# A change to a kernel

A Trainium2 kernel in raw Bass. Each change is traced through the code before it is run; then its result is given, and at the end why.

## The inputs

From the reference program:

~~~python
kernel_name = 'mk_xattn_seq_d2_seqx_r4_8b6be6'
~~~

The reference program's inputs, by name, type and shape:

~~~text
x: float32 [2, 512, 512]
ctx_1024: float32 [2, 1024, 256]
pos_1xS: int32 [1, 512]
mask_BxS_ik0: int32 [2, 512]
L0_xattn_ln_in_w: float32 [512]
L0_xattn_ln_post_attn_w: float32 [512]
L0_xattn_ln_post_cross_w: float32 [512]
L0_xattn_v_qkv: float32 [512, 1536]
L0_xattn_l_qkv: float32 [512, 1536]
L0_xattn_v_dense: float32 [512, 512]
L0_xattn_l_dense: float32 [512, 512]
L0_xattn_cq_w: float32 [512, 256]
L0_xattn_ckv_w: float32 [256, 512]
L0_xattn_cdense_w: float32 [256, 512]
L0_xattn_v_gate: float32 [512, 1376]
L0_xattn_v_up: float32 [512, 1376]
L0_xattn_v_down: float32 [1376, 512]
L0_xattn_l_gate: float32 [512, 1376]
L0_xattn_l_up: float32 [512, 1376]
L0_xattn_l_down: float32 [1376, 512]
L1_xattn_W_mem: float32 [512, 256]
L1_xattn_W_gate: float32 [512, 1024]
L1_xattn_b_gate: float32 [512]
L1_xattn_norm_w: float32 [512]
~~~

## The kernel

This version passes the check below. Parts that the changes do not touch are left out, as marked.

~~~python
import numpy as np
import concourse.bass as bass
from concourse import mybir
from contextlib import ExitStack
F32 = mybir.dt.float32
F32R = mybir.dt.float32r
BF16 = mybir.dt.bfloat16
I32 = mybir.dt.int32
U32 = mybir.dt.uint32
ALU = mybir.AluOpType
ACT = mybir.ActivationFunctionType
AX = mybir.AxisListType.X
P = 128
B, L, H = 2, 512, 512
T = B * L // P
TB = L // P
KH = H // P
NH = 16
HD = H // NH
C = 256
KC = C // P
CHD = C // NH
# ... lines 23 to 26 left out
NEG = -1e30
PAIRS = NH // 2
UNITS = B * PAIRS
SLOTS = 6
ONES = 96
GROUPS = (0, 64)
CROWS = 3 * CHD
CSTEPS = 2 * TB
FS = [384, 384, 384, 224]
NORMS = ["in", "cross", "mlp"]
# ... lines 37 to 50 left out
    a = np.outer(np.arange(L, dtype=np.float32), inv).astype(np.float32)
    return np.concatenate([np.cos(a), np.sin(a), -np.sin(a)], axis=1).astype(np.float32)
# ... lines 53 to 60 stand in the diff
        todo = []
        def at_end(what, since):
            u, r = divmod(since, TB)
# ... lines 64 to 66 left out
        v = y - values_lag
        if x < n:
            todo.append(("scores", x // TB, x % TB))
# ... lines 70 to 77 stand in the diff
        if v >= 4 and r == TB - 1 and u < UNITS and u % PAIRS == PAIRS - 1:
            todo.append(("context", u // PAIRS, 0))
        steps.append(todo)
    return steps
def cross_attention_steps():
    lead = CSTEPS + 5
    n = UNITS * CSTEPS
    steps = []
    for x in range(n + lead + 4):
        todo = []
        y = x - lead
        def at(what, since, arg=0):
# ... lines 90 to 111 left out
def xattn_kernel(nc, x, ctx_in, pos, tt, ln_in_w, ln_attn_w, ln_cross_w, v_qkv, l_qkv, v_dense, l_dense,
# ... lines 113 to 119 left out
    qkv_w, dense_w = [l_qkv, v_qkv], [l_dense, v_dense]
    gate_w, up_w, down_w = [l_gate, v_gate], [l_up, v_up], [l_down, v_down]
    def scratch(name, shape, dt=F32):
        return nc.dram_tensor(name, shape, dt, kind="Internal").ap()
# ... lines 124 to 130 left out
    with ctx:
        def sem(name):
            return ctx.enter_context(nc.semaphore(name))
        base = (nc.sbuf_base + 31) // 32 * 32
        place = [base]
        def sb_at(name, shape, dt, offset):
            return nc.alloc_sbuf_tensor_at(name, shape, dt, offset=offset)
        def keep(name, shape, dt):
            words = int(np.prod(shape[1:])) * (2 if dt == BF16 else 4)
            t = sb_at(name, shape, dt, place[0])
            place[0] += (words + 31) // 32 * 32
            return t
# ... lines 143 to 147 left out
        actT_hi_at = place[0]
        actT_hi = keep("actT_hi", [P, KH, B * L], F32R)
# ... lines 150 to 158 stand in the diff
        pos_i = keep("pos_i", [P, TB], I32)
        is_v = keep("is_v", [P, T], F32)
        is_l = keep("is_l", [P, T], F32)
        vision_count = keep("vision_count", [1, T + 1], I32)
        eq_tmp = keep("eq_tmp", [P, T], F32)
# ... lines 164 to 171 stand in the diff
        xs = keep("xs", [P, 2, H], F32)
        stage_hi = keep("stage_hi", [P, 2, H], F32R)
        stage_lo = keep("stage_lo", [P, 2, H], F32R)
        KB = 1024
# ... lines 176 to 181 left out
        area_d = area(36 * KB)
# ... lines 183 to 200 left out
        w_raw = {c: sb_at(f"w_raw_{c}", [P, 2, KH, H], F32, raw_at[c]) for c in hi_at}
# ... lines 202 to 208 left out
        q_stacks, k_stacks, v_stacks = {}, {}, {}
        v_at = [area_c, area_c + 2 * KB, area_c + 4 * KB, area_c + 6 * KB, area_f, area_f + 2 * KB]
        for kind in ("self", "cross"):
# ... lines 212 to 218 stand in the diff
                  for i, (n, at) in enumerate(((8, area_b), (4, actT_hi_at + 8 * KB), (4, actT_lo_at + 8 * KB)))]
        heads_out = sb_at("heads_out", [P, TB, H], F32, area_c + 8 * KB)
        cheads_out = sb_at("cheads_out", [P, TB, C], F32, area_c + 8 * KB)
        cq_raw = sb_at("cq_raw", [P, KH, C], F32, area_e)
        cq_hi = sb_at("cq_hi", [P, KH, C], F32R, area_e + 4 * KB)
        cq_lo = sb_at("cq_lo", [P, KH, C], F32R, area_e + 8 * KB)
# ... lines 225 to 231 left out
        ff_raw = [sb_at(f"ff_raw{s}", [P, ff_words], F32, [area_e, area_a + 36 * KB][s]) for s in range(2)]
# ... lines 233 to 293 left out
        def wait_filled(eng, product):
            place_, n = filled_as[product]
            eng.wait_ge(bank_filled[place_], n + 1)
            return banks[place_]
        def wait_used(eng, *last_two):
            for product in last_two:
                wait_filled(eng, product)
        def free(ins, product):
            ins.then_inc(bank_freed[filled_as[product][0]], 1)
        def wait_emptied(eng, product):
            place_, n = filled_as[product]
            eng.wait_ge(bank_freed[place_], n + 1)
        consts_ready = sem("consts_ready")
# ... lines 307 to 313 left out
        raw_in = [sem(f"raw_in{i}") for i in range(3)]
        weights_ready = [sem(f"weights_ready{i}") for i in range(3)]
        high_copied = [sem(f"high_copied{i}") for i in range(3)]
        k_raw_in = [sem(f"k_raw_in{i}") for i in range(2 * KH)]
# ... lines 318 to 323 left out
        small_w_in = sem("small_w_in")
        small_w_ready = sem("small_w_ready")
        hi_done = sem("hi_done")
        stage_out = [sem(f"stage_out{i}") for i in range(2)]
        v_out = [sem(f"v_out{i}") for i in range(2)]
        squares_done = sem("squares_done")
# ... lines 330 to 333 left out
        stack_in = [sem(f"stack_in{i}") for i in range(SLOTS)]
        rows_in = [sem(f"rows_in{i}") for i in range(SLOTS)]
        parts_done = sem("parts_done")
        max_row_ready = sem("max_row_ready")
        values_done = sem("values_done")
# ... lines 339 to 344 stand in the diff
        pool_chain = sem("pool_chain")
# ... lines 346 to 364 left out
        stage_no = {k: i for i, k in enumerate(staged)}
        hi_no = {}
# ... lines 367 to 381 stand in the diff
        FF_ITEMS = [(e, f, t) for e, f in ff_cuts for t in FF_TILES[e]]
        FF_GROUPS = [range(0, len(FS) * T)]
# ... lines 384 to 390 left out
        cut_at = {}
        for c in ["k", "v", "q", "dense"] + ff_cuts:
# ... lines 393 to 399 stand in the diff
        def weight_pieces(cut):
            s = cut_at[cut][0]
            if isinstance(cut, str):
                return [(w_hi[cut][:, e, k, :], w_lo[cut][:, e, k, :], w_raw[cut][:, e, k, :])
                        for e in range(2) for k in range(KH)]
            fw = FS[cut[1]]
            a = KH * 2 * fw
            ends = [(P, 0, a // 2), (P, a // 2, a), (P, a, a + fw // P * H)]
            if fw % P:
                ends.append((fw % P, a + fw // P * H, a + (fw // P + 1) * H))
            return [(ff_hi[s][0:n, c0:c1], ff_lo[s][0:n, c0:c1], ff_raw[s][0:n, c0:c1]) for n, c0, c1 in ends]
        pieces, copies = [0, 0, 0], [0, 0, 0]
        split_count, copy_before = {}, {}
        for c in cut_at:
# ... lines 414 to 420 stand in the diff
            c, i = divmod(n, T)
            if c + 1 == len(ff_cuts) or len(group) == T - B:
# ... lines 423 to 427 left out
                now = [i - 2] if 2 <= i < 2 + number and n < group.stop else []
# ... lines 429 to 434 stand in the diff
        cross_steps = cross_attention_steps()
# ... lines 436 to 449 left out
        def free_skipped(eng, product):
            eng.sem_inc(bank_freed[filled_as[product][0]], 1)
# ... lines 452 to 455 left out
        def _(pe):
# ... lines 457 to 547 left out
            def attend_self():
                for todo in self_steps:
                    for what, u, r in todo:
                        slot, use = slot_of[("self", u)]
                        qs, ks, vs = q_stacks["self"][slot], k_stacks["self"][slot], v_stacks["self"][slot]
                        if what == "rot":
                            turn_rotated(*ROTATED[u - 2])
                        elif what == "scores":
                            if r == 0:
                                pe.wait_ge(stack_in[slot], stack_full[("self", u)])
                                if u < SLOTS:
                                    pe.wait_ge(stack_set, slot + 1)
                            for n in (2 * r, 2 * r + 1):
                                j, i = divmod(n, TB)
# ... lines 562 to 594 stand in the diff
                                               probs[:, n % 4, j, r * P:L], start=(r == 0), stop=(r == TB - 1))
# ... lines 596 to 608 left out
            def turn_rows(kind, u, place_):
# ... lines 610 to 617 stand in the diff
                for i in range(TB):
                    product = (kind, "ctxT", b, i)
# ... lines 620 to 627 left out
            def attend_cross():
                for todo in cross_steps:
                    for what, u, r in todo:
                        slot, use = slot_of[("cross", u)]
                        qs, ks, vs = q_stacks["cross"][slot], k_stacks["cross"][slot], v_stacks["cross"][slot]
                        if what == "scores":
                            if r == 0:
                                pe.wait_ge(stack_in[slot], stack_full[("cross", u)])
# ... lines 636 to 638 left out
                            for h, g in enumerate(GROUPS):
                                mm = pe.matmul(acc[:, h, :], qs[g:g + CROWS, j, i * P:(i + 1) * P], ks[g:g + CROWS, j, :],
                                               start=True, stop=True)
# ... lines 642 to 648 stand in the diff
                                acc = claim(pe, product, turn_bank())
                                mm = pe.matmul(acc[:, :], ks[g:g + CROWS + 2, j, c * P:(c + 1) * P],
# ... lines 651 to 898 left out
        def _(act):
# ... lines 900 to 922 left out
            def copy_high(cut, i=None):
                s = cut_at[cut][0]
                for hi, lo, raw in weight_pieces(cut)[slice(None) if i is None else slice(i, i + 1)]:
                    act.activation(hi, raw, ACT.Copy).then_inc(high_copied[s], 1)
# ... lines 927 to 962 left out
            def evict(c, t):
                acc = wait_filled(act, ("qkv", c, t, 0))
                if c == "v":
                    if t >= 2:
                        act.wait_ge(v_out[t % 2], 16 * (t // 2))
                    else:
                        act.wait_ge(consts_ready, 4)
                    dst, src = v_tile[:, t % 2, :, 0:HD], acc[:, :].rearrange("p (h d) -> p h d", h=NH)
                else:
# ... lines 972 to 975 left out
                    dst, src = mixed[:, m % 2, :], acc[:, :]
                free(act.activation(dst, src, ACT.Copy, scale=is_l[:, t:t + 1]), ("qkv", c, t, 0))
            for c, t in SEQ:
# ... lines 979 to 988 left out
                if c == "q" and t == 0:
                    for i in range(KH, 2 * KH):
# ... lines 991 to 999 stand in the diff
                if v == UNITS:
# ... lines 1001 to 1019 stand in the diff
                    wait_filled(act, (kind, "PVT", u - 2))
                free(act.activation(pv_out[:, u % 2, :], acc[:, :], ACT.Copy), (kind, "PV", u))
            def attend_self():
                scale = 1.0 / np.sqrt(HD)
                for todo in self_steps:
                    for what, u, r in todo:
                        if what == "rot":
                            staged_hi(("rotT", *ROTATED[u - 2]))
                        elif what == "max_rows":
                            rows_of_maxima("self", u)
                        elif what == "probs":
                            n = u * TB + r
                            if n >= 4:
                                lu, lr = divmod(n - 4, TB)
                                if lr == 3:
                                    wait_filled(act, ("self", "PV", lu))
                                else:
                                    act.wait_ge(values_done, 3 * lu + lr + 1)
                            for j in range(2):
# ... lines 1039 to 1044 stand in the diff
                            for i in range(TB):
                                act_hi(("self", "ctxT", u, i), u * TB + i, KH)
            def attend_cross():
                scale = 1.0 / np.sqrt(CHD)
                for todo in cross_steps:
# ... lines 1050 to 1055 stand in the diff
                                act.wait_ge(quads_done, (TB - 1) * (u - 1) + c + 1)
                            elif u >= 1:
# ... lines 1058 to 1068 left out
            for n in range(T + 3):
                if 2 <= n < T + 2:
                    act_hi(("actT", "cross", n - 2), n - 2)
                if n < T:
                    squares("cross", n, ("dense", n, 1))
                if n in CQ_STEPS:
# ... lines 1075 to 1082 stand in the diff
            for n in range(T + 3):
                if n >= 3:
# ... lines 1085 to 1088 left out
            def feed_forward(group):
                for n in range(group.start, group.stop + 1):
                    if n < group.stop:
                        e, f, t = items[n]
                        acc = wait_filled(act, ("gu", e, f, t))
                        if n >= 2:
                            act.wait_ge(hid_done, n - 1)
                        def silu():
                            act.activation(silu_g[:, n % 2, 0:FS[f]], acc[:, 0, 0:FS[f]], ACT.Silu).then_inc(silu_done, 1)
# ... lines 1098 to 1105 left out
                    if n > group.start:
                        e, f, t = items[n - 1]
                        product = ("hidT", e, f, t)
                        if n >= 3:
                            e0, f0, t0 = items[n - 3]
# ... lines 1111 to 1201 left out
        def _(dve):
            chain = [0]
            def link(ins):
                chain[0] += 1
                ins.then_inc(dve_chain, 1)
                dve.wait_ge(dve_chain, chain[0])
# ... lines 1208 to 1296 left out
            for c, t in SEQ:
# ... lines 1298 to 1303 left out
                src = acc[:, :].rearrange("p (h d) -> p h d", h=NH) if c == "v" else acc[:, :]
                with dve.If(vision[t] > 0):
                    ins = dve.scalar_tensor_tensor(out=dst, in0=src, scalar=masks[1][:, t:t + 1], in1=dst,
# ... lines 1307 to 1323 left out
                dve.tensor_tensor(by_cos[:, m % 2, :], by_cos[:, m % 2, :], by_sin[:, m % 2, :], ALU.add).then_inc(rotated, 1)
# ... lines 1325 to 1328 left out
            def parts_of_maxima(kind, u):
                v = u + (0 if kind == "self" else UNITS)
# ... lines 1331 to 1339 stand in the diff
                        if what == "rot":
                            staged_lo(("rotT", *ROTATED[u - 2]))
                        elif what == "scores":
                            for n in (2 * r, 2 * r + 1):
                                j, i = divmod(n, TB)
                                product = ("self", "S", u, j, i)
# ... lines 1346 to 1353 stand in the diff
                            parts_of_maxima("self", u)
                        elif what == "turn_back":
                            acc = wait_filled(dve, ("self", "PVT", u))
                            pair = u % PAIRS
                            if u == PAIRS:
                                for i in range(TB):
                                    wait_filled(dve, ("self", "ctxT", 0, i))
                            v4 = acc[:, :].rearrange("p (i j d) -> p i j d", i=TB, j=2)
                            link(dve.reciprocal(inv_den[:, u % 2, :, :], v4[:, :, :, HD]))
                            dst = heads_out[:, :, 2 * pair * HD:(2 * pair + 2) * HD].rearrange("p i (j d) -> p i j d", j=2)
                            ins = dve.tensor_tensor(dst, v4[:, :, :, 0:HD],
                                                    inv_den[:, u % 2, :, :].unsqueeze(3).to_broadcast([P, TB, 2, HD]), ALU.mult)
                            ins.then_inc(heads_done, 1)
                            dve.wait_ge(heads_done, u + 1)
                            dve.sem_inc(bank_freed[filled_as[("self", "PVT", u)][0]], 1)
                        elif what == "context":
                            for i in range(TB):
                                act_lo(("self", "ctxT", u, i), u * TB + i, KH)
            def attend_cross():
                for todo in cross_steps:
                    for what, u, r in todo:
                        if what == "scores":
                            j, i = divmod(r, TB)
                            product = ("cross", "S", u, j, i)
# ... lines 1378 to 1384 stand in the diff
                                wait_emptied(dve, ("cross", "S", u, 1, i))
                            parts_of_maxima("cross", u)
                        elif what == "turn_back":
# ... lines 1388 to 1394 left out
                            dst = cheads_out[:, :, 2 * pair * CHD:(2 * pair + 2) * CHD].rearrange("p i (j d) -> p i j d", j=2)
# ... lines 1396 to 1398 left out
                            dve.wait_ge(heads_done, UNITS + u + 1)
                            dve.sem_inc(bank_freed[filled_as[("cross", "PVT", u)][0]], 1)
# ... lines 1401 to 1406 stand in the diff
                if n < T:
                    for e in range(2):
                        add_expert(("dense", n, e), n, e)
                        wait_emptied(dve, ("dense", n, e))
                if 1 <= n <= T:
                    if n == 1:
                        wait_filled(dve, ("self", "PVT", UNITS - 1))
# ... lines 1414 to 1433 left out
            def feed_forward(group):
                for n in range(group.start, group.stop + 2):
# ... lines 1436 to 1453 left out
                        dve.sem_inc(bank_freed[filled_as[("gu", e, f, t)][0]], 1)
                    if group.start < n <= group.stop:
# ... lines 1456 to 1461 left out
                        def hid_lo():
                            ins = dve.tensor_tensor(hidT_lo[:, s, 0:full, :], tiles(acc, full),
# ... lines 1464 to 1523 left out
            for n in range(T + 3):
# ... lines 1525 to 1541 left out
                if 2 <= n < T + 2:
# ... lines 1543 to 1552 left out
                    ins = dve.scalar_tensor_tensor(out=stage0[:, :], in0=stage1[:, :], scalar=1.0,
# ... lines 1554 to 1578 left out
        def _(pool):
            chain = [0]
            def link(ins):
                chain[0] += 1
                ins.then_inc(pool_chain, 1)
                pool.wait_ge(pool_chain, chain[0])
            pool.memset(tt_next[:, :], 0).then_inc(next_zeroed, 1)
            link(pool.memset(ident[:, :], 0.0))
            pool.affine_select(out=ident[:, :], in_=ident[:, :], compare_op=ALU.not_equal, fill=1.0, base=0,
                               pattern=[[-1, P]], channel_multiplier=1).then_inc(consts_ready, 1)
            pool.memset(minus_half[:, :], -0.5).then_inc(consts_ready, 1)
            pool.wait_ge(consts_ready, 2)
            pool.memset(cv_tile[:, :, :, CHD:2 * CHD], 1.0).then_inc(consts_ready, 1)
            def split(hi, lo, raw, ready):
                link(pool.tensor_copy(hi, raw))
                pool.tensor_tensor(lo, raw, hi.bitcast(F32), ALU.subtract).then_inc(ready, 1)
            def take_rest(cut, some=None):
                s = cut_at[cut][0]
                for i, (hi, lo, raw) in enumerate(weight_pieces(cut)):
                    if some is not None and i not in some:
                        continue
                    pool.wait_ge(high_copied[s], copy_before[cut] + i + 1)
                    pool.tensor_tensor(lo, raw, hi.bitcast(F32), ALU.subtract).then_inc(weights_ready[s], 1)
            def norm_scale(stage, t):
                i = NORMS.index(stage)
                pool.wait_ge(squares_done, i * T + t + 1)
                link(pool.tensor_scalar(sum_sq[:, i, t:t + 1], sum_sq[:, i, t:t + 1], 1.0 / H, EPS, ALU.mult, ALU.add))
# ... lines 1606 to 1620 stand in the diff
            pool.wait_ge(pos_ready, 1)
# ... lines 1622 to 1626 left out
            pool.memset(v_tile[:, :, :, HD:64], 1.0).then_inc(consts_ready, 1)
            take_rest("k", range(KH, 2 * KH))
            def set_ones(slots):
                for s in slots:
                    pool.memset(raw32(k_stacks["self"][s][ONES:ONES + 2, :, :]), 1.0).then_inc(stack_set, 1)
                    pool.wait_ge(stack_set, s + 1)
            for c, t in SEQ:
# ... lines 1634 to 1638 left out
                wait_emptied(pool, ("qkv", c, t, 1))
# ... lines 1640 to 1652 left out
                if t == 0:
                    nxt = {"k": "q", "q": "v"}[c]
                    wait_weights(pool, nxt, KH)
                    take_rest(nxt, range(KH, 2 * KH))
# ... lines 1657 to 1683 stand in the diff
            wait_filled(pool, ("self", "ctxT", B - 1, TB - 1))
            split(cd_hi[:, :, :], cd_lo[:, :, :], cd_raw[:, :, :], small_w_ready)
            pool.wait_ge(raw_in[0], raw_count[ff_cuts[0]])
            wait_used(pool, ("dense", T - 1, 0), ("dense", T - 1, 1))
# ... lines 1688 to 1694 left out
            for t in range(T):
                pool.wait_ge(squares_done, 3 * T + t + 1)
# ... lines 1697 to 1699 left out
        def _(sp):
            def rows(w):
                return w.rearrange("(k p) n -> p k n", p=P)
# ... lines 1703 to 1792 left out
            for c, t in SEQ:
                if c == "v":
                    wait_emptied(sp, ("qkv", "v", t, 1))
                    sp.dma_start(v_scr[t * P:(t + 1) * P, :], v_tile[:, t % 2, :, :].rearrange("p h d -> p (h d)"))\
                        .then_inc(v_out[t % 2], 16)
                elif ROTATED.index((c, t)) >= 2:
                    store_rotated(*ROTATED[ROTATED.index((c, t)) - 2])
                if c == "v" and t in (TB, TB + 1):
                    if t == TB:
                        stored(("rotT", "q", TB - 1))
                        for i in range(2):
                            sp.wait_ge(v_out[i], 16 * (TB // 2))
                    load_self(t - TB)
            wait_used(sp, ("qkv", "q", T - 1, 0), ("qkv", "q", T - 1, 1))
            wait_used(sp, ("qkv", "v", T - 1, 0), ("qkv", "v", T - 1, 1))
# ... lines 1808 to 1826 stand in the diff
                    sp.dma_start(w_row[:, :], row_on_all(ln_cross_w)).then_inc(w_row_in, 16)
            sp.wait_ge(small_w_ready, 1)
            sp.dma_start(cd_raw[:, :, :], rows(cdense_w)).then_inc(small_w_in, 16)
# ... lines 1830 to 1833 left out
            for b in range(B):
                for m in range(KC):
                    d = cq_scr[m * PAIRS:(m + 1) * PAIRS, :, :, b * L:(b + 1) * L]
                    store_staged(("cqT", b, m), (d[:, 0], d[:, 1]), lambda a: a)
                stored(("cqT", b, KC - 1))
# ... lines 1839 to 1874 stand in the diff
            wait_filled(sp, ("actT", "mlp", T - 1))
# ... lines 1876 to 1894 left out
def kernel(**inputs):
# ... lines 1896 to 1901 left out
    for name in _INS:
        a = _np.ascontiguousarray(inputs[name])
        arrays[f"in_{name}_dram"] = a
        args.append(nc.dram_tensor(f"in_{name}_dram", a.shape, _mybir.dt.from_np(a.dtype), kind="ExternalInput").ap())
    for i, (shape, dtype) in enumerate(_OUTS):
        dt = _mybir.dt.from_np(_np.dtype(dtype))
        args.append(nc.dram_tensor(f"out_{i}_dram", shape, dt, kind="ExternalOutput").ap())
# ... lines 1909 to 1912 left out
~~~

## The check

Each version is built for the chip and then run in the instruction-level simulator with its race detector on. The run must end, and the outputs must be finite and agree with the reference within bounds. A version can fail by a data race, a semaphore race, a deadlock, NaN or inf, wrong values, a read of memory that it has not written, or a refusal by the build. The simulator fills memory that was never written with NaN and refuses most reads of bytes that still belong to an earlier tile.

## Change 1, to the kernel above

~~~diff
--- before.py
+++ after.py
@@ -53,8 +53,8 @@
 def raw32(ap):
     return ap.bitcast(F32)
 def self_attention_steps():
-    rows_lag, values_lag = 2, 1
-    lead = TB + 4
+    rows_lag, values_lag = 2, 2
+    lead = TB + 5
     n = UNITS * TB
     steps = []
     for x in range(lead + n + values_lag + 6):
@@ -70,8 +70,8 @@
         at_end("max_parts", x - 1)
         if 0 <= y < n:
             todo.append(("probs", y // TB, y % TB))
-        if 0 <= v < n:
-            todo.append(("values", v // TB, v % TB))
+        if 0 <= v < n and v % 2:
+            todo += [("values", v // TB, v % TB - 1), ("values", v // TB, v % TB)]
         at_end("max_rows", x - rows_lag)
         at_end("turn_back", v - 2)
         u, r = divmod(v - 4, TB)
@@ -150,9 +150,6 @@
         actT_lo_at = place[0]
         actT_lo = keep("actT_lo", [P, KH, B * L], F32R)
         ident = keep("ident", [P, P], F32)
-        ident_bf = keep("ident_bf", [P, P], BF16)
-        hide_s = keep("hide_s", [P, P], BF16)
-        hide_t = keep("hide_t", [P, P], BF16)
         w_row = keep("w_row", [P, H], F32)
         rot_at = place[0]
         rot = keep("rot", [P, TB, 3 * HD // 2], F32)
@@ -164,8 +161,8 @@
         sum_sq = keep("sum_sq", [P, 4, T], F32)
         rstd = keep("rstd", [P, 4, T], F32)
         minus_half = keep("minus_half", [P, 1], F32)
-        row_max = keep("row_max", [P, 2, TB, 2], F32)
-        max_parts = keep("max_parts", [P, 2, TB, 4], F32R)
+        row_max = keep("row_max", [P, 2, 2, TB], F32)
+        max_parts = keep("max_parts", [P, 2, 2, 2, TB], F32R)
         inv_den = keep("inv_den", [P, 2, TB, 2], F32)
         den = keep("den", [P, 2, T], F32)
         square_out = keep("square_out", [P, H], BF16)
@@ -212,7 +209,8 @@
             q_stacks[kind] = [sb_at(f"q_{kind}{s}", [P, 2, L], F32R, area_a + 8 * s * KB) for s in range(SLOTS)]
             k_stacks[kind] = [sb_at(f"k_{kind}{s}", [P, 2, L], F32R, area_a + (8 * s + 4) * KB) for s in range(SLOTS)]
             v_stacks[kind] = [sb_at(f"v_{kind}{s}", [P, 512], F32, v_at[s]) for s in range(SLOTS)]
-        self_rows = sb_at("self_rows", [P, 2, L], F32R, area_d + 32 * KB)
+        self_rows = sb_at("self_rows", [P, 2, P], F32R, area_d + 32 * KB)
+        hide = square_out
         probs = sb_at("probs", [P, 4, 2, L], F32, area_b)
         add_halves = sb_at("add_halves", [P, 2, 2 * CHD], F32, rot_at)
         cprobs = [sb_at(f"cprobs{i}", [P, n, L], F32, at)
@@ -339,6 +337,7 @@
         quads_done = sem("quads_done")
         halves_ready = sem("halves_ready")
         heads_done = sem("heads_done")
+        causal_done = sem("causal_done")
         stack_set = sem("stack_set")
         silu_done = sem("silu_done")
         hid_done = sem("hid_done")
@@ -367,15 +366,17 @@
         ff_cuts = [(e, f) for e in range(2) for f in range(len(FS))]
         FIRST_FREE = UNITS % SLOTS
         slot_of, slot_uses = {}, [0] * SLOTS
-        stack_loads = [0] * SLOTS
-        stack_full = {}
-        for kind, dmas in (("self", 7), ("cross", 9)):
+        stack_loads, row_loads = [0] * SLOTS, [0] * SLOTS
+        stack_full, rows_full = {}, {}
+        for kind, dmas, row_dmas in (("self", 7, 1), ("cross", 9, 2)):
             for u in range(UNITS):
                 s = (u + (FIRST_FREE if kind == "cross" else 0)) % SLOTS
                 slot_of[(kind, u)] = (s, slot_uses[s])
                 slot_uses[s] += 1
                 stack_loads[s] += 16 * dmas
                 stack_full[(kind, u)] = stack_loads[s]
+                row_loads[s] += 16 * row_dmas
+                rows_full[(kind, u)] = row_loads[s]
         EXPERT_PLACES = [(A0, A1), (H0, H1)]
         LATE_TURNS = [("in", t) for t in range(3, T)]
         FF_TILES = [list(range(T)), [b * TB + i for i in reversed(range(TB)) for b in range(B)]]
@@ -393,7 +394,7 @@
             s = {"k": 0, "v": 1, "q": 2, "dense": 0}.get(c, None) if isinstance(c, str) else ff_cuts.index(c) % 2
             cut_at[c] = (s, uses[s])
             uses[s] += 1
-        raw_count, loaded = {}, [16 * 2 * KH, 16 * 2]
+        raw_count, loaded = {}, [0, 16 * 2]
         for e, f in ff_cuts:
             loaded[cut_at[(e, f)][0]] += 16 * (4 if FS[f] % P else 3)
             raw_count[(e, f)] = loaded[cut_at[(e, f)][0]]
@@ -414,7 +415,7 @@
             s, n = cut_at[c][0], len(weight_pieces(c))
             pieces[s] += n
             split_count[c] = pieces[s]
-            if c not in ("dense", ff_cuts[0]):
+            if c != ff_cuts[0]:
                 copy_before[c] = copies[s]
                 copies[s] += n
         def split_pieces(group, n):
@@ -429,6 +430,23 @@
             return [(ff_cuts[c + 1], i) for i in now]
         def wait_weights(eng, cut, later=0):
             eng.wait_ge(weights_ready[cut_at[cut][0]], split_count[cut] - later)
+        def load_ff(eng, n):
+            e, f = ff_cuts[n]
+            s = cut_at[(e, f)][0]
+            f0, fw = sum(FS[:f]), FS[f]
+            a = KH * 2 * fw
+            if n >= 2:
+                wait_weights(eng, ff_cuts[n - 2])
+            gu = ff_raw[s][:, 0:a].rearrange("p (k g n) -> p k g n", k=KH, g=2)
+            for g, w in enumerate((gate_w[e], up_w[e])):
+                eng.dma_start(gu[:, :, g, :], w.rearrange("(k p) n -> p k n", p=P)[:, :, f0:f0 + fw]).then_inc(raw_in[s], 16)
+            full = fw // P
+            dn = ff_raw[s][:, a:a + full * H].rearrange("p (k n) -> p k n", k=full)
+            eng.dma_start(dn, down_w[e][f0:f0 + full * P, :].rearrange("(k p) n -> p k n", p=P)).then_inc(raw_in[s], 16)
+            if fw % P:
+                w = fw % P
+                eng.dma_start(ff_raw[s][0:w, a + full * H:a + (full + 1) * H],
+                              down_w[e][f0 + full * P:f0 + fw, :]).then_inc(raw_in[s], 16)
         self_steps = self_attention_steps()
         for i, at in enumerate((2, 3)):
             self_steps[at].append(("rot", i, 0))
@@ -562,33 +580,28 @@
                                 product = ("self", "S", u, j, i)
                                 acc = claim(pe, product, work_bank())
                                 width = max(256, (i + 1) * P)
-                                pe.matmul(acc[:, 0:width], qs[0:ONES, j, i * P:(i + 1) * P], ks[0:ONES, j, 0:width],
-                                          start=True, stop=True)
-                                mm = pe.matmul(acc[:, i * P:(i + 1) * P], ident_bf[:, :], hide_s[:, :],
-                                               start=False, stop=True, skip_group_check=True)
+                                mm = pe.matmul(acc[:, 0:width], qs[0:ONES, j, i * P:(i + 1) * P], ks[0:ONES, j, 0:width],
+                                               start=True, stop=True)
                                 fill_done(mm, product)
                         elif what == "max_rows":
                             turn_rows("self", u, work_bank())
                         elif what == "probs":
                             if r == 0:
-                                pe.wait_ge(rows_in[slot], 16 * 2 * (use + 1))
+                                pe.wait_ge(rows_in[slot], rows_full[("self", u)])
                             for j in range(2):
                                 product = ("self", "T", u, r, j)
                                 acc = claim(pe, product, (H1, H2, H3)[(2 * (u * TB + r) + j) % 3])
                                 first = min(r * P, L - 256)
-                                pe.matmul(acc[:, first:L], ks[0:ONES + 2, j, r * P:(r + 1) * P],
-                                          qs[0:ONES + 2, j, first:L], start=True, stop=True)
-                                mm = pe.matmul(acc[:, r * P:(r + 1) * P], ident_bf[:, :], hide_t[:, :],
-                                               start=False, stop=True, skip_group_check=True)
+                                mm = pe.matmul(acc[:, first:L], ks[0:ONES + 2, j, r * P:(r + 1) * P],
+                                               qs[0:ONES + 2, j, first:L], start=True, stop=True)
                                 fill_done(mm, product)
                         elif what == "values":
                             product = ("self", "PV", u)
                             if r == 0:
                                 claim(pe, product, A0)
                             acc = banks[A0]
-                            for j in range(2):
-                                wait_emptied(pe, ("self", "T", u, r, j))
                             n = u * TB + r
+                            pe.wait_ge(causal_done, n + 1)
                             for j in range(2):
                                 mm = pe.matmul(acc[j * 64:(j + 1) * 64, r * P:L],
                                                vs[:, (2 * r + j) * 64:(2 * r + j + 1) * 64],
@@ -610,8 +623,8 @@
                 pe.wait_ge(parts_done, u + 1 + (0 if kind == "self" else UNITS))
                 product = (kind, "max_rows", u)
                 acc = claim(pe, product, place_)
-                for i in range(TB):
-                    mm = pe.transpose(acc[0:4, i * P:(i + 1) * P], max_parts[:, u % 2, i, :].bitcast(F32), ident[:, :])
+                parts = max_parts[:, u % 2, :, :, :].rearrange("p a j i -> p (a j i)")
+                mm = pe.transpose(acc[0:4 * TB, 0:P], parts.bitcast(F32), ident[:, :])
                 fill_done(mm, product)
             def turn_heads(kind, b, src, nk, next_bank):
                 pe.wait_ge(heads_done, (b + 1) * PAIRS + (0 if kind == "self" else UNITS))
@@ -642,7 +655,7 @@
                             fill_done(mm, product)
                         elif what == "probs":
                             if r == 0:
-                                pe.wait_ge(rows_in[slot], 16 * 2 * (use + 1))
+                                pe.wait_ge(rows_in[slot], rows_full[("cross", u)])
                             c, j = divmod(r, 2)
                             for h, g in enumerate(GROUPS):
                                 product = ("cross", "T", u, r, h)
@@ -991,9 +1004,10 @@
                         copy_high("q", i)
             act.wait_ge(vision_counted, 1)
             vision = [load_count(act, t) for t in range(T + 1)]
+            def key(v):
+                return ("self" if v < UNITS else "cross", v % UNITS)
             def rows_of_maxima(kind, u):
-                product = (kind, "max_rows", u)
-                acc = wait_filled(act, product)
+                acc = wait_filled(act, (kind, "max_rows", u))
                 v = u + (0 if kind == "self" else UNITS)
                 if v == 0:
                     act.wait_ge(rotated, 2 * T)
@@ -1001,19 +1015,15 @@
                     act.wait_ge(stage_out[0], 32 * (len(staged) // 2))
                     act.wait_ge(stage_out[1], 32 * (len(staged) // 2))
                 if v >= 2:
-                    before = slot_of[("self" if v - 2 < UNITS else "cross", (v - 2) % UNITS)]
-                    act.wait_ge(rows_in[before[0]], 32 * (before[1] + 1))
-                rows = (self_rows if kind == "self" else stage_hi)[:, v % 2, :]
-                free(act.activation(rows[0:4, :], acc[0:4, :], ACT.Copy), product)
-                wait_emptied(act, product)
+                    act.wait_ge(rows_in[slot_of[key(v - 2)][0]], rows_full[key(v - 2)])
+                if kind == "cross":
+                    free(act.activation(stage_hi[0:4 * TB, v % 2, 0:P], acc[0:4 * TB, 0:P], ACT.Copy), (kind, "max_rows", u))
+                    return
+                free(act.activation(self_rows[0:4 * TB, u % 2, :], acc[0:4 * TB, 0:P], ACT.Copy), (kind, "max_rows", u))
+                wait_emptied(act, (kind, "max_rows", u))
                 slot = slot_of[(kind, u)][0]
-                qs = q_stacks[kind][slot]
-                for part in range(2):
-                    if kind == "self":
-                        dst, src = qs[ONES + part:ONES + part + 1, :, :], rows[2 * part:2 * part + 2, :]
-                    else:
-                        dst, src = qs[GROUPS[part] + CROWS:GROUPS[part] + CROWS + 2, :, :], rows[0:4, :]
-                    act.dma_start(raw32(dst), raw32(src)).then_inc(rows_in[slot], 16)
+                act.dma_start(raw32(q_stacks[kind][slot][ONES:ONES + 2, :, :]),
+                              raw32(self_rows[0:4 * TB, u % 2, :])).then_inc(rows_in[slot], 16)
             def take_values(kind, u):
                 acc = wait_filled(act, (kind, "PV", u))
                 if u >= 2:
@@ -1039,6 +1049,11 @@
                                 acc = wait_filled(act, ("self", "T", u, r, j))
                                 free(act.activation(probs[:, n % 4, j, r * P:L], acc[:, r * P:L], ACT.Exp, scale=scale),
                                      ("self", "T", u, r, j))
+                            if r == 2 and 1 <= u <= 2 * KH:
+                                if u == 1:
+                                    wait_used(act, ("qkv", "k", T - 1, 0), ("qkv", "k", T - 1, 1))
+                                act.wait_ge(k_raw_in[u - 1], 32)
+                                copy_high("dense", u - 1)
                         elif what == "values" and r == TB - 1:
                             take_values("self", u)
                         elif what == "context":
@@ -1050,6 +1065,10 @@
                     for what, u, r in todo:
                         if what == "max_rows":
                             rows_of_maxima("cross", u)
+                            if u == 2:
+                                act.wait_ge(small_w_ready, 2)
+                                wait_filled(act, ("cqT", B - 1, KC - 1))
+                                load_ff(act, 0)
                         elif what == "probs":
                             c = r // 2
                             if u >= 1 and c < TB - 1:
@@ -1075,8 +1094,7 @@
                     b = CQ_STEPS.index(n)
                     if b == 0:
                         for v in (UNITS - 2, UNITS - 1):
-                            slot, use = slot_of[("self", v)]
-                            act.wait_ge(rows_in[slot], 32 * (use + 1))
+                            act.wait_ge(rows_in[slot_of[("self", v)][0]], rows_full[("self", v)])
                     for m in range(KC):
                         staged_hi(("cqT", b, m), lambda a: a[:, 0, :])
             attend_cross()
@@ -1331,9 +1349,9 @@
                 if v >= 2:
                     k2 = "self" if v - 2 < UNITS else "cross"
                     wait_filled(dve, (k2, "max_rows", (v - 2) % UNITS))
-                link(dve.tensor_copy(max_parts[:, u % 2, :, 0:2], row_max[:, u % 2, :, :]))
-                dve.tensor_tensor(max_parts[:, u % 2, :, 2:4], row_max[:, u % 2, :, :],
-                                  max_parts[:, u % 2, :, 0:2].bitcast(F32), ALU.subtract).then_inc(parts_done, 1)
+                link(dve.tensor_copy(max_parts[:, u % 2, 0, :, :], row_max[:, u % 2, :, :]))
+                dve.tensor_tensor(max_parts[:, u % 2, 1, :, :], row_max[:, u % 2, :, :],
+                                  max_parts[:, u % 2, 0, :, :].bitcast(F32), ALU.subtract).then_inc(parts_done, 1)
             def attend_self():
                 for todo in self_steps:
                     for what, u, r in todo:
@@ -1346,8 +1364,11 @@
                                 acc = wait_filled(dve, product)
                                 if n == 0 and u >= 2:
                                     dve.wait_ge(parts_done, u - 1)
-                                free(dve.tensor_reduce(row_max[:, u % 2, i, j:j + 1], acc[:, 0:(i + 1) * P], AX, ALU.max,
-                                                       negate=True), product)
+                                width = (i + 1) * P
+                                free(dve.tensor_tensor_reduce(out=acc[:, 0:width], in0=acc[:, 0:width],
+                                                              in1=hide[:, L - width:L], scale=-1.0, scalar=-NEG,
+                                                              op0=ALU.add, op1=ALU.min,
+                                                              accum_out=row_max[:, u % 2, j, i:i + 1]), product)
                         elif what == "max_parts":
                             for p_ in (("self", "S", u, 1, TB - 2), ("self", "S", u, 1, TB - 1)):
                                 wait_emptied(dve, p_)
@@ -1378,7 +1399,7 @@
                             acc = wait_filled(dve, product)
                             if r == 0:
                                 dve.wait_ge(parts_done, u + UNITS - 1)
-                            free(dve.tensor_reduce(row_max[:, u % 2, i, j:j + 1], acc[:, :, :].rearrange("p a b -> p (a b)"),
+                            free(dve.tensor_reduce(row_max[:, u % 2, j, i:i + 1], acc[:, :, :].rearrange("p a b -> p (a b)"),
                                                    AX, ALU.max, negate=True), product)
                         elif what == "max_parts":
                             for i in (TB - 2, TB - 1):
@@ -1401,6 +1422,7 @@
                         elif what == "context":
                             for i in range(TB):
                                 act_lo(("cross", "ctxT", u, i), u * TB + i, KC)
+            dve.wait_ge(consts_ready, 5)
             attend_self()
             dve.wait_ge(w_row_in, 32)
             for n in range(T + 3):
@@ -1606,15 +1628,6 @@
                 pool.tensor_tensor(rstd[:, i, t:t + 1], sum_sq[:, i, t:t + 1], minus_half[:, :], ALU.pow).then_inc(rstd_done, 1)
             norm_scale("in", 0)
             norm_scale("in", 1)
-            link(pool.memset(ident_bf[:, :], 0.0))
-            link(pool.affine_select(out=ident_bf[:, :], in_=ident_bf[:, :], compare_op=ALU.not_equal, fill=1.0, base=0,
-                                    pattern=[[-1, P]], channel_multiplier=1))
-            link(pool.memset(hide_s[:, :], 0.0))
-            link(pool.memset(hide_t[:, :], 0.0))
-            link(pool.affine_select(out=hide_s[:, :], in_=hide_s[:, :], compare_op=ALU.is_ge, fill=NEG, base=0,
-                                    pattern=[[-1, P]], channel_multiplier=1))
-            link(pool.affine_select(out=hide_t[:, :], in_=hide_t[:, :], compare_op=ALU.is_ge, fill=NEG, base=0,
-                                    pattern=[[1, P]], channel_multiplier=-1))
             norm_scale("in", 2)
             take_rest("k", range(KH))
             norm_scale("in", 3)
@@ -1657,27 +1670,43 @@
                 elif t == 3 and c == "q":
                     pool.wait_ge(by_sin_done, m + 1)
                     set_ones(range(2))
+                elif t == TB and c == "k":
+                    pool.wait_ge(squares_done, T)
+                    pool.wait_ge(consts_ready, 4)
+                    link(pool.memset(hide[:, :], 0.0))
+                    pool.affine_select(out=hide[:, L - P:L], in_=hide[:, L - P:L], compare_op=ALU.is_ge, fill=NEG, base=0,
+                                       pattern=[[-1, P]], channel_multiplier=1).then_inc(consts_ready, 1)
             pool.wait_ge(by_sin_done, 2 * T)
             wait_used(pool, ("qkv", "v", T - 1, 0), ("qkv", "v", T - 1, 1))
             wait_used(pool, ("qkv", "q", T - 1, 0), ("qkv", "q", T - 1, 1))
             set_ones(range(2, SLOTS))
-            wait_used(pool, ("qkv", "k", T - 1, 0), ("qkv", "k", T - 1, 1))
-            pool.wait_ge(raw_in[0], 16 * 2 * KH)
-            for hi, lo, raw in weight_pieces("dense"):
-                split(hi, lo, raw, weights_ready[0])
-            pool.wait_ge(small_w_in, 16)
-            split(cq_hi[:, :, :], cq_lo[:, :, :], cq_raw[:, :, :], small_w_ready)
-            pool.wait_ge(small_w_ready, 1)
+            halves = ident[:, :].rearrange("p (j h d) -> p j h d", j=2, h=2)
             pool.wait_ge(rotated, 2 * T)
-            halves = ident[:, :].rearrange("p (j h d) -> p j h d", j=2, h=2)
             pool.tensor_tensor(add_halves[:, :, :], halves[:, :, 0, :], halves[:, :, 1, :], ALU.add).then_inc(halves_ready, 1)
-            pool.wait_ge(halves_ready, 1)
-            for u in range(SLOTS):
+            def set_cross_ones(u):
                 slot = slot_of[("cross", u)][0]
                 wait_filled(pool, ("self", "PV", UNITS - SLOTS + u))
                 for g in GROUPS:
                     pool.memset(raw32(k_stacks["cross"][slot][g + 32:g + 64, :, :]), 1.0).then_inc(stack_set, 1)
                     pool.wait_ge(stack_set, SLOTS + 2 * u + g // 64 + 1)
+            def attend_self():
+                for todo in self_steps:
+                    for what, u, r in todo:
+                        if what != "probs":
+                            continue
+                        for j in range(2):
+                            wait_emptied(pool, ("self", "T", u, r, j))
+                        block_ = probs[:, (u * TB + r) % 4, :, r * P:(r + 1) * P]
+                        pool.affine_select(out=block_, in_=block_, compare_op=ALU.is_ge, fill=0.0, base=0,
+                                           pattern=[[0, 2], [1, P]], channel_multiplier=-1).then_inc(causal_done, 1)
+                        if r == 3 and 1 <= u <= 2 * KH:
+                            take_rest("dense", [u - 1])
+                        if r == 3 and u > UNITS - SLOTS:
+                            set_cross_ones(u - 1 - UNITS + SLOTS)
+            attend_self()
+            set_cross_ones(SLOTS - 1)
+            pool.wait_ge(small_w_in, 16)
+            split(cq_hi[:, :, :], cq_lo[:, :, :], cq_raw[:, :, :], small_w_ready)
             for t in range(T):
                 norm_scale("cross", t)
             pool.wait_ge(small_w_in, 32)
@@ -1808,19 +1837,26 @@
             for u in range(2, TB):
                 load_self(u)
                 store_rotated(*ROTATED[u - TB])
+            def store_rows(u):
+                wait_emptied(sp, ("cross", "max_rows", u))
+                slot = slot_of[("cross", u)][0]
+                for g in GROUPS:
+                    sp.dma_start(raw32(q_stacks["cross"][slot][g + CROWS:g + CROWS + 2, :, :]),
+                                 raw32(stage_hi[0:4 * TB, u % 2, 0:P])).then_inc(rows_in[slot], 16)
+            sp.wait_ge(v_out[0], 16 * (T // 2))
             load_self(TB)
             load_self(TB + 1)
             for u in range(UNITS):
-                if TB <= u < TB + 2 * KH:
-                    e, k = divmod(u - TB, KH)
-                    sp.dma_start(w_raw["dense"][:, e, k, :], dense_w[e][k * P:(k + 1) * P, :]).then_inc(raw_in[0], 16)
+                if u < 2 * KH:
+                    e, k = divmod(u, KH)
+                    sp.dma_start(w_raw["dense"][:, e, k, :], dense_w[e][k * P:(k + 1) * P, :]).then_inc(k_raw_in[u], 16)
                 if 1 <= u < UNITS - SLOTS + 1:
                     if u + SLOTS - 1 == PAIRS:
                         stored(("rotT", "q", T - 1))
                         for i in range(2):
                             sp.wait_ge(v_out[i], 16 * (T // 2))
                     load_self(u + SLOTS - 1)
-                if u == UNITS - 1:
+                if u == UNITS - SLOTS:
                     wait_weights(sp, "dense")
                     sp.dma_start(cq_raw[:, :, :], rows(cq_w)).then_inc(small_w_in, 16)
                     wait_filled(sp, ("actT", "in", T - 1))
@@ -1839,36 +1875,17 @@
                 if b == 0:
                     for u in range(SLOTS):
                         load_cross_queries(u)
-            def load_ff(n):
-                e, f = ff_cuts[n]
-                s = cut_at[(e, f)][0]
-                f0, fw = sum(FS[:f]), FS[f]
-                a = KH * 2 * fw
-                if n >= 2:
-                    wait_weights(sp, ff_cuts[n - 2])
-                gu = ff_raw[s][:, 0:a].rearrange("p (k g n) -> p k g n", k=KH, g=2)
-                sp.dma_start(gu[:, :, 0, :], rows(gate_w[e])[:, :, f0:f0 + fw]).then_inc(raw_in[s], 16)
-                sp.dma_start(gu[:, :, 1, :], rows(up_w[e])[:, :, f0:f0 + fw]).then_inc(raw_in[s], 16)
-                full = fw // P
-                dn = ff_raw[s][:, a:a + full * H].rearrange("p (k n) -> p k n", k=full)
-                sp.dma_start(dn, rows(down_w[e][f0:f0 + full * P, :])).then_inc(raw_in[s], 16)
-                if fw % P:
-                    w = fw % P
-                    sp.dma_start(ff_raw[s][0:w, a + full * H:a + (full + 1) * H],
-                                 down_w[e][f0 + full * P:f0 + fw, :]).then_inc(raw_in[s], 16)
             for u in range(UNITS):
+                store_rows(u)
                 if 1 <= u < UNITS - SLOTS + 1:
                     load_cross_keys(u + SLOTS - 1)
                     load_cross_queries(u + SLOTS - 1)
                 if u == 2:
-                    sp.wait_ge(small_w_ready, 2)
-                    wait_filled(sp, ("cqT", B - 1, KC - 1))
-                    load_ff(0)
                     wait_filled(sp, ("actT", "cross", T - 1))
                     sp.dma_start(w_row[:, :], row_on_all(ln_attn_w)).then_inc(w_row_in, 16)
             wait_filled(sp, ("cross", "PV", UNITS - 1))
             for n in range(1, len(ff_cuts)):
-                load_ff(n)
+                load_ff(sp, n)
             wait_weights(sp, ff_cuts[-2])
             sp.dma_start(wg_raw[:, :, :], rows(W_gate)).then_inc(lmem_in, 16)
             sp.dma_start(wm_raw[:, :, :], rows(W_mem)).then_inc(lmem_in, 16)
~~~

### Trace

1. The diff, hunk by hunk:
   - The self lag and lead change to 2 and TB+5. "values" are issued in pairs.
   - `ident_bf`, `hide_s` and `hide_t` go.
   - `row_max` becomes [P,2,2,TB] and `max_parts` [P,2,2,2,TB]. `self_rows` becomes [P,2,P], and `hide` is `square_out`.
   - Semaphore `causal_done` is added, as are `rows_full` (16 for self, 32 for cross).
   - `raw_in[0]` counting starts at 0, and "dense" joins `copy_before`.
   - `load_ff` becomes a shared function.
   - PE drops its mask matmuls, waits on `causal_done`, and makes one transpose into [16,128].
   - ACT issues one self row DMA, copies the dense high parts, and issues `load_ff(act, 0)`.
   - DVE uses `tensor_tensor_reduce` and waits `consts_ready` 5.
   - Pool builds `hide`, zeroes the causal triangles, splits dense piecewise, and sets the cross ones earlier.
   - SP stores the cross rows, loads dense on `k_raw_in` from u=0, loads `cq_raw` at u=10, and gains a `v_out[0]` wait.

2. Do the paired steps keep the probs ring of four safe? Values 0 and 1 are issued at v=1, which is y=3. ACT probs n=4 at y=4 needs `values_done` 1, from values 0 at y=3. Probs n=5 needs values 1, also y=3. Probs n=7 waits PV 0, whose last part (v=3) is issued at y=5. In the middle, n=30 needs values 26, issued with 27 at y=29. At the end n=64, v=63 is odd, so the last pair is issued. The step range lead+n+8 reaches v=n+5, past the context's v-4. No cycle shows here.

3. Row maxima order. `parts` flattens as (a j i), so the transpose row is a*8+j*4+i with 128 queries in its columns. The DMA goes from 16x128 = 2048 words to `qs[ONES:ONES+2, :, :]`, 2x2x512 = 2048 words. Row-major, a is the partition, j the middle dimension, and i*128+q the column. High parts land on 96 and low parts on 97. Cross sends the same 2048 words to g+48 and g+49 for both groups, matching the old four-row order. The destination's partition step stays in dim 0.

4. Row reduction. `acc` (PSUM fp32) plus `hide` (SBUF bf16), times -1, reduced with min from 1e30, gives -max. Is it legal? There is one PSUM tensor input and the PSUM write is 4-byte, as the Trainium skill's PSUM page requires for VectorE. Writing in place over S is harmless: nothing else reads S, and `free` sits on this instruction. For i=0, width 128 selects `hide[:, 384:512]`, the triangle. For i=3, width 512 puts the triangle on columns 384 to 511, the diagonal block. The select keeps p-c>=0, key not after query. The intermediate -1e30 is finite. The order of scale and op0 in the builder is not printed; with op0 before scale the sign is right.

5. `hide` bytes. `square_out` is [P,512] bf16, the needed width. Pool waits `squares_done` T, then `consts_ready` 4, then memset, a link, and the select making 5. DVE waits 5 before `attend_self()`. The next squares on ACT are "cross" ones tied to dense product n, which follows the self context and so every DVE read. Could the pool wait at ("k", TB) deadlock? That needs the late input squares to depend on later pool work; the ACT squares loop and SEQ are left out, so this stays open and is not counted as a fault.

6. The causal triangle after Exp. T has keys on partitions and queries along free. Pattern [[0,2],[1,P]] minus partition keeps query>=key over [P,2,128]. Pool waits both T products emptied, so both Exps have written. PE waits `causal_done` n+1 before reading slot n%4, and ACT rewrites the slot only after PE's values for n-4. For n=0 PE waits 1, for n=63 it waits 64, and pool makes 64 increments. Before masking, can Exp reach inf? It needs a score over about 88*5.66, near 500, above the causal maximum; ordinary activations do not suggest that. The later select writes zero regardless.

7. Removed PE waits on T emptied: pool's waits cover them transitively. Removed mask matmuls: `start=True` on the remaining one overwrites the region. Columns below `r*P` are not read.

8. Dense weights. SP raises `k_raw_in[u]` to 32 at u=0..7; ACT waits for it at units 1..8. ACT first waits for the last k products before overwriting `w_hi`. `copy_before["dense"]`=8, so pool waits 9..16 on `high_copied[0]`, and ACT copies at r=2 before pool's r=3. `wait_weights(sp, "dense")`=16 at u=10 is met after unit 8. SP reaches u=10 with `load_self(14)` issued and needs nothing later. Is the raw destination still in use at u=0, where the load formerly began at u=4? SP has by then waited for the last q and v products, hence for their weight splits. `raw_at` is left out, so overlap with some other tile cannot be settled.

9. `raw_in[0]`. Dense no longer increments it, so ff cut 0 counts 48. The pool wait and `loaded` both start from 0. `copies[0]` is 16 when cut 2 starts, matching 8 k plus 8 dense copies.

10. Row semaphores. `rows_in[slot]` gets 16 per self unit and 32 per cross unit, and every reader uses `rows_full`. Slot 4 has self units 4 and 10 (16, 32), then cross 0 (64). `self_rows` and `stage_hi` halves wait for v-2. SP `store_rows(u)` waits max_rows emptied, so the ACT copy has landed.

11. Could SP be late and hang? `store_rows(u)` follows `load_cross_keys(u+4)`, which needs PV u-2. PE finishes that at about x=8u+5 plus the lag, while probs u begin at 8u+13. There is no cycle. `load_ff(act, 0)` at u=2 waits on pool and PE work that does not depend on cross attention.

12. Cross ones. Pool at unit 11 waits PV 10 and writes slot 4, the slot of cross 0. The last call waits PV 15. `stack_set` goes 6, then 7 up to 18, in the old order. The cq split now follows; SP waits `small_w_ready` 1 only after its self loop.

13. Added `v_out[0]` wait: full count 64 for four stores, all issued earlier by SP.

14. Weighing. No printed line yields a fault. The riskiest new access is the in-place pool write of `probs`, closed by `pe.wait_ge(causal_done, n + 1)` with the two `wait_emptied` calls. The remaining risks are unseen: the dense raw address and the squares wait on pool. The forecast is a pass.

Verdict before the run: it passes the check (chance of passing: 71 in 100).

### Result

The version produced NaN or inf.

~~~text
NonfiniteError: dt.float32@pair1_set+896:[[1024, 128], [1, 128]]_acted has 1 nonfinite elements, 0.006103515625%
~~~

## Trying a fix

The message reports one nonfinite element, 1/16384 of a 128 by 128 tile, at offset 896 in rows of 1024 words. That is column 384 of the second bank of a PSUM pair, likely a `("self", "T", u, 3, j)` product read by the `ACT.Exp` over `acc[:, r * P:L]`. The change dropped the `hide_t` matmul, so future keys reach Exp unmasked. `row_max` still covers causal keys only, so nothing bounds a future score minus that maximum; above about 88 after scaling, Exp gives inf. Step 6 raised this and dismissed it. Pool's `affine_select` zeroes the entry only after the inf is written. A repair must bound the diagonal block before Exp. An uncapped bias only moves the limit, and a VectorE clamp needs another handshake. Restoring the T mask matmul and its two constants is direct; S masking stays on VectorE, and cross attention has no causal mask.

~~~diff
--- before.py
+++ after.py
@@ -151,4 +151,6 @@
         actT_lo = keep("actT_lo", [P, KH, B * L], F32R)
         ident = keep("ident", [P, P], F32)
+        ident_bf = keep("ident_bf", [P, P], BF16)
+        hide_t = keep("hide_t", [P, P], BF16)
         w_row = keep("w_row", [P, H], F32)
         rot_at = place[0]
@@ -593,6 +595,8 @@
                                 acc = claim(pe, product, (H1, H2, H3)[(2 * (u * TB + r) + j) % 3])
                                 first = min(r * P, L - 256)
-                                mm = pe.matmul(acc[:, first:L], ks[0:ONES + 2, j, r * P:(r + 1) * P],
-                                               qs[0:ONES + 2, j, first:L], start=True, stop=True)
+                                pe.matmul(acc[:, first:L], ks[0:ONES + 2, j, r * P:(r + 1) * P],
+                                          qs[0:ONES + 2, j, first:L], start=True, stop=True)
+                                mm = pe.matmul(acc[:, r * P:(r + 1) * P], ident_bf[:, :], hide_t[:, :],
+                                               start=False, stop=True, skip_group_check=True)
                                 fill_done(mm, product)
                         elif what == "values":
@@ -1629,4 +1633,10 @@
             norm_scale("in", 0)
             norm_scale("in", 1)
+            link(pool.memset(ident_bf[:, :], 0.0))
+            link(pool.affine_select(out=ident_bf[:, :], in_=ident_bf[:, :], compare_op=ALU.not_equal, fill=1.0, base=0,
+                                    pattern=[[-1, P]], channel_multiplier=1))
+            link(pool.memset(hide_t[:, :], 0.0))
+            link(pool.affine_select(out=hide_t[:, :], in_=hide_t[:, :], compare_op=ALU.is_ge, fill=NEG, base=0,
+                                    pattern=[[1, P]], channel_multiplier=-1))
             norm_scale("in", 2)
             take_rest("k", range(KH))
~~~

Future keys now enter Exp near -1e30 and leave as zero, whatever their original score. The pool select then rewrites zeros, and its `causal_done` counts are unchanged. The two constants take 512 bytes per partition, less than the 768 held before the change, and are linked where they were built before. The added matmul signals through the same `fill_done`. The main risk is a second fault beyond this stop: the wrong row maximum, the dense raw address or the new orders of waits. Chance of passing: 72 in 100.

The patched version failed with a data race.

~~~text
RaceCondition: Serialization hazard (Pool instruction with Q7 core 2 writing SBUF partitions 32-47 then Pool instruction with Q7 core 0 writing SBUF partitions 32-47): the earlier instruction is Pool instruction #148 and engine Pool is only synchronized with Pool instructions through #144 when the current instruction issues; two Q7 cores both reading, or both writing, the same 16 SBUF partitions at the same time can corrupt data and hang the Pool engine (seen on trn2 hardware). Make the Pool engine wait for the earlier instruction's completion before it issues the current one.
Earlier instruction:
[cut]
~~~

### A second try, on top of the first

The inf no longer shows; the run now stops on a race of the change's own in Pool, absent from the first message. The earlier instruction's text is cut. Core 2 on partitions 32-47 fits an operand starting at 0; core 0 there fits one starting at 32, the `pool.memset` over `g + 32:g + 64` with g=0 in `set_cross_ones`. At u=11, r=3 the loop calls it straight after the `affine_select` on `block_`. Its wait on PV 10 covers, through PE's `causal_done` wait, the selects up to (10,3). The four of unit 11 then follow, which likely makes #144 select (10,3) and #148 select (11,3). A repair has to wait for the latest select: `causal_done` at `(u + 1) * TB`, for u=11 to 15. It belongs at this call, since the call after the loop waits for PV 15 and so covers all 64.

~~~diff
--- before.py
+++ after.py
@@ -1713,4 +1713,5 @@
                             take_rest("dense", [u - 1])
                         if r == 3 and u > UNITS - SLOTS:
+                            pool.wait_ge(causal_done, (u + 1) * TB)
                             set_cross_ones(u - 1 - UNITS + SLOTS)
             attend_self()
~~~

With the wait, every earlier Pool instruction is complete before core 0 starts at partition 32; the memsets already wait on `stack_set`, so the next select is covered too. The dense subtractions start at partition 0, as the selects do. Counts 48 to 64 are reached by selects already issued, so no deadlock is added. What remains is the part after unit 11: cross rows, `load_ff` from ACT, left-out address overlaps and the values. Chance of passing: 76 in 100.

The patched version passed the check.

The last run confirms that both messages are gone and the outputs pass; the patched version was not run on a chip. The patches cure both faults. They give up the T side of moving the causal mask off PE, while S masking stays on DVE. The select on `block_` now rewrites zeros. It and the waits on `causal_done` could go only if PE's waits on the emptied T products came back, since PE must still not read `probs` before Exp has written it. The bank behind the first message and the numbering of #144 stay likely readings.

## Why change 1 failed

The rule that decides the first fault comes from the check and the message: a nonfinite activation result fails, even where a later write replaces it. Before the change the NEG matmul stood in front of Exp.

Whether a chip's output suffers is unclear: the inf lies in a block the select overwrites before PE reads it. Not run on a chip.

The second fault rests on the Trainium skill's GPSIMD page: consecutive Pool instructions are no barrier between Q7 cores. Cores are counted from the operand's start partition, so the same partitions can change core between two instructions, which then need a wait or an explicit drain between them if both write or both read those partitions. The select and the memset write different bytes; the message's rule goes by the 16 SBUF partitions that two cores both write, or both read. Before the change `pool.wait_ge(halves_ready, 1)` stood ahead of the first cross memset, and no selects ran between the memsets.

The trace in hindsight. Step 6 went wrong. It asked the right question, "can Exp reach inf" before masking, computed a threshold near 500, and closed it with "ordinary activations do not suggest that". No printed line bounds the scores or shows the inputs. It then added "The later select writes zero regardless", though the check lists "NaN or inf" as a failure. Size could not be fixed from print, but the risk should have led the forecast.

Step 7 treated the removed mask matmuls only as a question of `start` flags and never listed what `hide_t` protected: Exp's input range.

Step 12 checked the slots and the `stack_set` counts of the cross ones, but not which Pool instructions were still open before a memset that starts at partition 32. Its own wait on PV 10 leaves the selects of unit 11 uncovered.

Step 14 says "No printed line yields a fault", but the select, the wait on PV 10 and the memset that make the race are all printed. It checked the order of the `probs` write against ACT and PE, and missed both the value that Exp gives and the order against Pool's next memset.

To carry over. When a causal mask moves from before Exp to after it while the subtracted maximum covers only allowed keys, treat the masked scores as unbounded and count overflow as a real risk unless a printed bound excludes it. A later overwrite with zero does not help under a check on intermediate results. When work is interleaved on Pool, compare the start partitions of each instruction with those of the Pool instructions that may still be running. Look for a completion wait where two different cores would both read or both write the same 16 partitions, or where one reads what the other writes.
